# Priming of slot-free and progress semaphores across the projection, attention and output phases, with their wait thresholds shifted to match

A Trainium2 kernel in raw Bass, reviewed for correctness before it was run.

## The reference

~~~python
import numpy as np
import jax
import jax.numpy as jnp
def _softmax(x, axis=-1):
    return jax.nn.softmax(x, axis=axis)
def _gelu(x):
    return jax.nn.gelu(x, approximate=True)
def _silu(x):
    return jax.nn.silu(x)
def _sigmoid(x):
    return jax.nn.sigmoid(x)
def _layernorm(x, axis=-1, eps=1e-5):
    m = jnp.mean(x, axis=axis, keepdims=True)
    v = jnp.var(x, axis=axis, keepdims=True)
    return (x - m) / jnp.sqrt(v + eps)
def _scatter_add(tgt, idx, src, axis=0):
    return tgt.at[idx].add(src)
def _segment_sum(src, seg, n):
    return jax.ops.segment_sum(src, seg, n)
kernel_name = 'mk_adj_preln_d1_adj_1024_094b8a'
def setup_inputs(seed: int = 0):
    np.random.seed(seed)
    _w = jnp.asarray
    def _rec_inputs():
        import jax
        import jax.numpy as jnp
        _gk = jax.random.key(seed)
        x = -0.0002928 + 1 * jax.random.normal(jax.random.fold_in(_gk, 1), (4096, 1024), jnp.float32)
        _a = jax.random.bernoulli(jax.random.fold_in(_gk, 2), 0.00390625, (4096, 4096))
        _a = jnp.logical_or(_a, jnp.swapaxes(_a, -1, -2))
        _a = jnp.logical_or(_a, jnp.eye(4096, dtype=bool))
        _af = _a.astype(jnp.float32)
        adj = _af
        return x, adj
    x, adj = _rec_inputs()
    def _L0_gnn_setup():
        import jax, jax.numpy as jnp
        import numpy as np
        N = 4096
        D_IN = 1024
        H = 16
        DH = D_IN // H
        ALPHA = 0.2
        MASK_VAL = -65500.0
        key = jax.random.key(seed)
        ks = jax.random.split(key, 7)
        x = jax.random.normal(ks[0], (N, D_IN), dtype=jnp.float32)
        adj = jax.random.randint(ks[1], (N, N), 0, 2).astype(jnp.float32)
        s = 1.0 / np.sqrt(D_IN)
        W_seq = jax.random.normal(ks[2], (D_IN, D_IN), dtype=jnp.float32) * s
        a1 = jax.random.normal(ks[3], (DH,), dtype=jnp.float32) / np.sqrt(DH)
        a2 = jax.random.normal(ks[4], (DH,), dtype=jnp.float32) / np.sqrt(DH)
        W_out = jax.random.normal(ks[5], (D_IN, D_IN), dtype=jnp.float32) * s
        b_out = jax.random.normal(ks[6], (D_IN,), dtype=jnp.float32) * 0.01
        return {'x': x, 'adj': adj, 'W_seq': W_seq, 'a1': a1, 'a2': a2, 'W_out': W_out, 'b_out': b_out}
    _L0_gnn_all = _L0_gnn_setup()
    _L0_gnn_in = {k: v for k, v in _L0_gnn_all.items() if k in ('W_seq', 'a1', 'a2', 'W_out', 'b_out', )}
    del _L0_gnn_all
    return {
        "x": x,
        "adj": adj,
        "L0_gnn_W_seq": _L0_gnn_in["W_seq"],
        "L0_gnn_a1": _L0_gnn_in["a1"],
        "L0_gnn_a2": _L0_gnn_in["a2"],
        "L0_gnn_W_out": _L0_gnn_in["W_out"],
        "L0_gnn_b_out": _L0_gnn_in["b_out"],
    }
def reference(x, adj, L0_gnn_W_seq, L0_gnn_a1, L0_gnn_a2, L0_gnn_W_out, L0_gnn_b_out):
    import jax
    import jax.numpy as jnp
    def _L0_gnn_ref(x, adj, W_seq, a1, a2, W_out, b_out):
        import jax, jax.numpy as jnp
        import numpy as np
        N = 4096
        D_IN = 1024
        H = 16
        DH = D_IN // H
        ALPHA = 0.2
        MASK_VAL = -65500.0
        seq = (x @ W_seq).reshape(N, H, DH)
        score1 = jnp.einsum('nhd,d->hn', seq, a1)
        score2 = jnp.einsum('nhd,d->hn', seq, a2)
        scores = score1[:, :, None] + score2[:, None, :]
        scores = jax.nn.leaky_relu(scores, negative_slope=ALPHA)
        scores = scores + (1.0 - adj)[None, :, :] * MASK_VAL
        attn = jax.nn.softmax(scores, axis=-1)
        hidden = jnp.einsum('hij,jhd->ihd', attn, seq).reshape(N, D_IN)
        hidden = hidden @ W_out + b_out
        return jax.nn.elu(hidden)
    h = jnp.maximum(_layernorm(x, axis=-1), 0.0)
    x = x + _L0_gnn_ref(h, adj, L0_gnn_W_seq, L0_gnn_a1, L0_gnn_a2, L0_gnn_W_out, L0_gnn_b_out)
    return x
_drawn_inputs = setup_inputs
def setup_inputs(seed=0):
    import zlib
    import numpy as np
    out = dict(_drawn_inputs(seed))
    spreads = {}
    factors = {'L0_gnn_a1': 3.409, 'L0_gnn_b_out': 6.555}
    for name, (base, spread) in spreads.items():
        noise = np.random.default_rng([zlib.crc32(name.encode()), seed]).standard_normal(out[name].shape)
        drawn = base * np.exp(spread * noise) if base else spread * noise
        out[name] = jnp.asarray(drawn.astype(out[name].dtype))
    for name, factor in factors.items():
        out[name] = (out[name] * factor).astype(out[name].dtype)
    return out
~~~

## The kernel before

This version passed the check below.

~~~python
from contextlib import ExitStack
import concourse.bass as bass
from concourse import mybir
F32 = mybir.dt.float32
F16 = mybir.dt.float16
BF16 = mybir.dt.bfloat16
F8 = mybir.dt.float8e4
U8 = mybir.dt.uint8
I8 = mybir.dt.int8
U32 = mybir.dt.uint32
ALU = mybir.AluOpType
ACT = mybir.ActivationFunctionType
AX_X = mybir.AxisListType.X
RMAX = bass.bass_isa.ReduceOp.max
P = 128
ALPHA = 0.2
EPS = 1e-5
ONE_F8 = 0x38
LO_SCALE = 4096.0
E_SCALE = 64.0
def build(nc, x, adj, w_seq, a1, a2, w_out, b_out, out):
    N, D = x.shape
    DH = a1.shape[0]
    H = D // DH
    T = N // P
    K = D // P
    BANK = 512
    NY = D // BANK
    Q = 4
    QJ = T // Q
    IG = 8
    GI = IG * P
    NG = T // IG
    J = 4
    C = T // J
    M1_SLOTS, M0_SLOTS = 4, 2
    DC = DH + 1
    NV = 4 * DC
    QT = T // NG
    PK = 5 * T
    ON_DVE = (0, 3, 4, 5, 6, 7)
    assert T % IG == 0 and QT * NG == T and NV <= BANK
    seq_d = nc.dram_tensor("seq_by_head", (H, P, T, DH), F32, kind="Internal").ap()
    pack_d = nc.dram_tensor("pack_by_head", (H, P, PK), F32, kind="Internal").ap()
    arow_d = nc.dram_tensor("a_by_head", (H, N), F32, kind="Internal").ap()
    hid_d = nc.dram_tensor("hidden", (N, D), F32, kind="Internal").ap()
    def tools(ctx):
        return (lambda name, shape, dt: ctx.enter_context(nc.sbuf_tensor(name, shape, dt)),
                lambda name, shape, dt: ctx.enter_context(nc.psum_tensor(name, shape, dt)),
                lambda name: ctx.enter_context(nc.semaphore(name)))
    def identity(pool, tile, zeroed, made):
        pool.memset(tile[:], 0.0).then_inc(zeroed, 1)
        pool.wait_ge(zeroed, 1)
        pool.affine_select(out=tile[:], in_=tile[:], compare_op=ALU.not_equal, fill=1.0, base=0,
                           pattern=[[-1, P]], channel_multiplier=1).then_inc(made, 1)
    def project(adjT, A, B):
        with ExitStack() as ctx:
            sb, ps, sem = tools(ctx)
            w = sb("w_seq_sb", [P, K, D], F32)
            x_in = sb("x_in", [P, D], F32)
            xn = sb("xn", [P, D], F32)
            hT = sb("hT", [P, 2, K, P], F32)
            seq = sb("seq", [P, H, DH], F32)
            prod = sb("prod", [P, H, DH], F32)
            adj_in = sb("adj_in", [P, Q, QJ * P], F32)
            ident = sb("ident", [P, P], F32)
            ident16 = sb("ident16", [P, P], BF16)
            a12 = sb("a12", [P, 2, DH], F32)
            stats = sb("stats", [P, 2, 6], F32)
            mv = sb("mv", [P, 2], F32)
            var = sb("var", [P, 1], F32)
            std = sb("std", [P, 1], F32)
            rstd = sb("rstd", [P, 1], F32)
            xT_ps = ps("xT_ps", [P, K, P], F32)
            y_ps = ps("y_ps", [P, 2, D], F32)
            adj_ps = ps("adj_ps", [P, 2, QJ, P], BF16)
            w_loaded = sem("w_loaded")
            a12_loaded = sem("a12_loaded")
            x_loaded = sem("x_loaded")
            adj_loaded = [sem(f"adj_loaded{q}") for q in range(Q)]
            adj_turned = sem("adj_turned")
            adj_bank_free = sem("adj_bank_free")
            zeroed, zeroed16 = sem("zeroed"), sem("zeroed16")
            ident_made = sem("ident_made")
            stats_made = sem("stats_made")
            stats_seen = sem("stats_seen")
            mv_made = sem("mv_made")
            var_made = sem("var_made")
            std_made = sem("std_made")
            rstd_made = sem("rstd_made")
            xn_made = sem("xn_made")
            xT_done = sem("xT_done")
            hT_made = sem("hT_made")
            y_done = sem("y_done")
            seq_made = sem("seq_made")
            seq_stored = sem("seq_stored")
            prod_made = sem("prod_made")
            score_made = sem("score_made")
            block = ctx.enter_context(nc.Block())
            @block.sync
            def _(sp):
                sp.dma_start(x_in[:], x[0:P, :]).then_inc(x_loaded, 16)
                sp.dma_start(w[:], w_seq.rearrange("(k p) n -> p k n", p=P)).then_inc(w_loaded, 16)
                sp.dma_start(a12[:, 0, :], a1.partition_broadcast(P)).then_inc(a12_loaded, 16)
                sp.dma_start(a12[:, 1, :], a2.partition_broadcast(P)).then_inc(a12_loaded, 16)
                with sp.Fori(0, T) as t:
                    for q in range(Q):
                        sp.wait_ge(adj_turned, Q * t + q + 1)
                        sp.dma_start(adj_in[:, q, :], adj[bass.ts(t, P), q * QJ * P:(q + 1) * QJ * P]
                                     ).then_inc(adj_loaded[q], 16)
                        if q == 1:
                            sp.wait_ge(xn_made, t + 1)
                            sp.dma_start(x_in[:], x[bass.ts((t + 1) % T, P), :]).then_inc(x_loaded, 16)
            @block.gpsimd
            def _(pool):
                identity(pool, ident, zeroed, ident_made)
                identity(pool, ident16, zeroed16, ident_made)
            @block.vector
            def _(dve):
                def norm(t):
                    dve.wait_ge(x_loaded, 16 * (t + 1))
                    for n in range(2):
                        dve.bn_stats(stats[:, n, :], x_in[:, n * D // 2:(n + 1) * D // 2]).then_inc(stats_made, 1)
                    dve.wait_ge(stats_made, 2 * (t + 1))
                    dve.sem_inc(stats_seen, 1)
                    dve.wait_ge(xn_made, t)
                    dve.sem_inc(stats_seen, 1)
                    dve.bn_aggr(mv[:], stats[:]).then_inc(mv_made, 1)
                    dve.wait_ge(mv_made, t + 1)
                    dve.tensor_scalar(var[:], mv[:, 1:2], EPS, None, ALU.add).then_inc(var_made, 1)
                    dve.wait_ge(std_made, t + 1)
                    dve.reciprocal(rstd[:], std[:]).then_inc(rstd_made, 1)
                    dve.wait_ge(rstd_made, t + 1)
                    dve.wait_ge(xT_done, 2 * t)
                    dve.tensor_scalar(xn[:], x_in[:], mv[:, 0:1], rstd[:], ALU.subtract, ALU.mult
                                      ).then_inc(xn_made, 1)
                dve.sem_inc(seq_made, 2)
                norm(0)
                dve.wait_ge(a12_loaded, 32)
                with dve.Fori(0, T // 2) as tp:
                    for s in range(2):
                        t = 2 * tp + s
                        norm(t + 1)
                        dve.wait_ge(y_done, t + 3)
                        dve.wait_ge(seq_stored, 16 * t)
                        dve.tensor_copy(seq[:].rearrange("p h d -> p (h d)"), y_ps[:, s, :]).then_inc(seq_made, 1)
                        dve.wait_ge(seq_made, t + 3)
                        for n, S in enumerate((A, B)):
                            dve.wait_ge(score_made, 2 * t + n)
                            dve.tensor_tensor(prod[:], seq[:],
                                              a12[:, n:n + 1, :].to_broadcast([P, H, DH]), ALU.mult
                                              ).then_inc(prod_made, 1)
                            dve.wait_ge(prod_made, 2 * t + n + 1)
                            dve.tensor_reduce(S[:, bass.ds(t, 1), :], prod[:], AX_X, ALU.add
                                              ).then_inc(score_made, 1)
            @block.scalar
            def _(act):
                def root(t):
                    act.wait_ge(var_made, t + 1)
                    act.activation(std[:], var[:], ACT.Sqrt).then_inc(std_made, 1)
                def take_h(t, s):
                    act.wait_ge(y_done, t + 1)
                    for n in range(2):
                        act.wait_ge(xT_done, 2 * t + n + 1)
                        act.activation(hT[:, s, n * K // 2:(n + 1) * K // 2, :],
                                       xT_ps[:, n * K // 2:(n + 1) * K // 2, :], ACT.Relu
                                       ).then_inc(hT_made, 1)
                def take_adj(t, q):
                    act.wait_ge(adj_turned, Q * (t + 1) + q + 1)
                    act.activation(adjT[:, q * QJ:(q + 1) * QJ, bass.ts(t, P)], adj_ps[:, q % 2, :, :],
                                   ACT.Copy, scale=float(ONE_F8)).then_inc(adj_bank_free, 1)
                act.sem_inc(adj_bank_free, 2)
                root(0)
                take_h(0, 0)
                with act.Fori(0, T // 2) as tp:
                    for s in range(2):
                        t = 2 * tp + s
                        root(t + 1)
                        take_adj(t, 0)
                        take_adj(t, 1)
                        take_h(t + 1, 1 - s)
                        take_adj(t, 2)
                        take_adj(t, 3)
                        act.wait_ge(seq_made, t + 3)
                        act.dma_start(seq_d[:, :, bass.ds(t, 1), :].rearrange("h p t d -> p h (t d)"), seq[:]
                                      ).then_inc(seq_stored, 16)
                act.wait_ge(seq_stored, 16 * T)
            @block.tensor
            def _(pe):
                def turn_x(t):
                    pe.wait_ge(xn_made, t + 1)
                    pe.wait_ge(hT_made, 2 * t)
                    for k in range(K):
                        i = pe.transpose(xT_ps[:, k, :], xn[:, k * P:(k + 1) * P], ident[:])
                        if k % (K // 2) == K // 2 - 1:
                            i.then_inc(xT_done, 1)
                def turn_adj(t, q):
                    pe.wait_ge(adj_loaded[q], 16 * (t + 1))
                    pe.wait_ge(adj_bank_free, Q * t + q + 1)
                    upper = adj_in[:, q, :].bitcast(BF16).rearrange("p (j c two) -> p j c two", j=QJ, two=2)
                    for j in range(QJ):
                        i = pe.transpose(adj_ps[:, q % 2, j, :], upper[:, j, :, 1], ident16[:])
                    i.then_inc(adj_turned, 1)
                pe.sem_inc(y_done, 2)
                pe.sem_inc(adj_turned, Q)
                pe.wait_ge(ident_made, 2)
                turn_x(0)
                pe.wait_ge(w_loaded, 16)
                with pe.Fori(0, T // 2) as tp:
                    for s in range(2):
                        t = 2 * tp + s
                        turn_adj(t, 0)
                        turn_adj(t, 1)
                        pe.wait_ge(seq_made, t + 1)
                        for k in range(K):
                            if k % (K // 2) == 0:
                                pe.wait_ge(hT_made, 2 * t + 2 * k // K + 1)
                            if k == K // 2:
                                turn_x(t + 1)
                            for n in range(NY):
                                i = pe.matmul(y_ps[:, s, n * BANK:(n + 1) * BANK], hT[:, s, k, :],
                                              w[:, k, n * BANK:(n + 1) * BANK], start=k == 0, stop=k == K - 1)
                        i.then_inc(y_done, 1)
                        turn_adj(t, 2)
                        turn_adj(t, 3)
    def factors(A, B):
        with ExitStack() as ctx:
            sb, ps, sem = tools(ctx)
            ident = sb("ident_f", [P, P], F32)
            top = sb("top", [P, H], F32)
            bmax = sb("bmax", [P, H], F32)
            diff = sb("diff", [P, H, T], F32)
            z = sb("z", [P, H, T], F32)
            zlo = sb("zlo", [P, H, T], F32)
            zhi = sb("zhi", [P, H, T], F32)
            e = sb("e", [P, 2, H, T], F32)
            pack = sb("pack", [P, H, PK], F32)
            aT = sb("aT", [H, N], F32)
            aT_ps = ps("aT_ps", [P, 2, BANK], F32)
            zeroed, ident_made = sem("zeroed_f"), sem("ident_made_f")
            top_made, bmax_made = sem("top_made"), sem("bmax_made")
            args_made = sem("args_made")
            e_made, pack_made = sem("e_made"), sem("pack_made")
            aT_done, aT_taken = sem("aT_done"), sem("aT_taken")
            stored = sem("factors_stored")
            block = ctx.enter_context(nc.Block())
            @block.gpsimd
            def _(pool):
                identity(pool, ident, zeroed, ident_made)
                pool.wait_ge(top_made, 1)
                pool.partition_all_reduce(bmax[:], top[:], P, RMAX).then_inc(bmax_made, 1)
            @block.vector
            def _(dve):
                def heads_first(S):
                    return S[:].rearrange("p t h -> p h t")
                dve.tensor_reduce(top[:], heads_first(B), AX_X, ALU.max).then_inc(top_made, 1)
                dve.tensor_scalar(pack[:, :, 0:T], heads_first(B), -1.0, None, ALU.mult).then_inc(pack_made, 1)
                dve.wait_ge(bmax_made, 1)
                wide = bmax[:].unsqueeze(2).to_broadcast([P, H, T])
                dve.tensor_tensor(diff[:], heads_first(B), wide, ALU.subtract).then_inc(args_made, 1)
                dve.tensor_tensor(z[:], heads_first(A), wide, ALU.add).then_inc(args_made, 1)
                dve.wait_ge(args_made, 2)
                dve.tensor_scalar(zlo[:], z[:], 0.0, 1.0 - ALPHA, ALU.min, ALU.mult).then_inc(args_made, 1)
                dve.tensor_scalar(zhi[:], z[:], 0.0, ALPHA - 1.0, ALU.max, ALU.mult).then_inc(args_made, 1)
                dve.wait_ge(e_made, 2)
                for n in range(2):
                    dve.tensor_scalar(pack[:, :, (n + 1) * T:(n + 2) * T], e[:, n, :, :], E_SCALE * LO_SCALE,
                                      None, ALU.mult).then_inc(pack_made, 1)
            @block.tensor
            def _(pe):
                pe.wait_ge(ident_made, 1)
                for g in range(T // 4):
                    if g >= 2:
                        pe.wait_ge(aT_taken, g - 1)
                    for n in range(4):
                        i = pe.transpose(aT_ps[0:H, g % 2, n * P:(n + 1) * P], A[:, 4 * g + n, :], ident[:])
                    i.then_inc(aT_done, 1)
            @block.scalar
            def _(act):
                for g in range(T // 4):
                    act.wait_ge(aT_done, g + 1)
                    act.activation(aT[:, g * BANK:(g + 1) * BANK], aT_ps[0:H, g % 2, :], ACT.Copy
                                   ).then_inc(aT_taken, 1)
                act.wait_ge(args_made, 4)
                act.activation(e[:, 0], diff[:], ACT.Exp).then_inc(e_made, 1)
                act.activation(e[:, 1], diff[:], ACT.Exp, scale=ALPHA).then_inc(e_made, 1)
                F = pack[:, :, 3 * T:5 * T].rearrange("p h (t two) -> p h t two", two=2)
                act.activation(F[:, :, :, 0], zlo[:], ACT.Exp).then_inc(pack_made, 1)
                act.activation(F[:, :, :, 1], zhi[:], ACT.Exp).then_inc(pack_made, 1)
            @block.sync
            def _(sp):
                sp.wait_ge(aT_taken, T // 4)
                sp.dma_start(arow_d, aT[:]).then_inc(stored, 16)
                sp.wait_ge(pack_made, 5)
                sp.dma_start(pack_d.rearrange("h p c -> p h c"), pack[:]).then_inc(stored, 16)
                sp.wait_ge(stored, 32)
    def attend(adjT):
        with ExitStack() as ctx:
            sb, ps, sem = tools(ctx)
            arow = sb("arow", [P, 2, GI], F32)
            m1 = sb("m1", [P, M1_SLOTS, J, GI], F8)
            m0 = sb("m0", [P, M0_SLOTS, J, GI], F8)
            vals = sb("vals", [P, 2, T, 2, 2, DC], F16)
            pack = sb("pack_h", [P, 2, PK], F32)
            seq1 = sb("seq1", [P, QT, DC], F32)
            prod = sb("prod_v", [P, 2, QT, DC], F32)
            lo_part = sb("lo_part", [P, 2, 2, 2, DC], F32)
            side = sb("side", [P, IG, 2, DC], F32)
            both, hid = side[:, :, 0, :], side[:, :, 1, 0:DH]
            rden = sb("rden", [P, IG, 1], F32)
            acc = ps("acc", [P, IG, BANK], F32)
            pack_loaded = [sem(f"pack_loaded{n}") for n in range(2)]
            seq_loaded = sem("seq_loaded")
            arow_loaded = [sem(f"arow_loaded{n}") for n in range(2)]
            ones_made = sem("ones_made")
            prod_made = sem("prod_v_made")
            hi_made = sem("hi_made")
            vals_made = sem("vals_made")
            above_act = sem("above_act")
            above_dve = sem("above_dve")
            m1_made = sem("m1_made")
            m0_made = sem("m0_made")
            masks_used = sem("masks_used")
            waits_passed = sem("waits_passed")
            acc_done = sem("acc_done")
            lo_taken = sem("lo_taken")
            acc_free = sem("acc_free")
            sides_scaled = sem("sides_scaled")
            both_made = sem("both_made")
            rden_made = sem("rden_made")
            hid_made = sem("hid_made")
            hid_stored = sem("hid_stored")
            block = ctx.enter_context(nc.Block())
            def head(hp, s, ahead):
                return (2 * hp + s + ahead) % H
            @block.sync
            def _(sp):
                def load_seq(h, q):
                    sp.dma_start(seq1[:, :, 0:DH], seq_d[bass.ds(h, 1), :, q * QT:(q + 1) * QT, :]
                                 .rearrange("h p t d -> (h p) t d")).then_inc(seq_loaded, 16)
                def load_pack(h, slot):
                    sp.dma_start(pack[:, slot, :], pack_d[bass.ds(h, 1), :, :].rearrange("h p c -> (h p) c")
                                 ).then_inc(pack_loaded[slot], 16)
                def load_arow(h, g, slot):
                    sp.dma_start(arow[:, slot, :], arow_d[bass.ds(h, 1), g * GI:(g + 1) * GI]
                                 .rearrange("h n -> (h n)").partition_broadcast(P)).then_inc(arow_loaded[slot], 16)
                load_pack(0, 0)
                load_arow(0, 0, 0)
                for q in range(NG):
                    if q:
                        sp.wait_ge(prod_made, 2 * q)
                    load_seq(0, q)
                with sp.Fori(0, H // 2) as hp:
                    for s in range(2):
                        for g in range(NG):
                            n = (2 * hp + s) * NG + g
                            if g == 0:
                                sp.wait_ge(hid_made, n)
                                load_pack(head(hp, s, 1), 1 - s)
                            sp.wait_ge(m1_made, C * n)
                            load_arow(head(hp, s, (g + 1) // NG), (g + 1) % NG, (g + 1) % 2)
                            sp.wait_ge(prod_made, 2 * (n + NG))
                            load_seq(head(hp, s, 1), g)
                            sp.wait_ge(hid_made, n + 1)
                            sp.dma_start(hid_d[g * GI:(g + 1) * GI, :]
                                         .rearrange("(t p) c -> p t c", p=P)[:, :, bass.ts(2 * hp + s, DH)],
                                         hid).then_inc(hid_stored, 16)
                sp.wait_ge(hid_stored, 16 * H * NG)
                for slot in range(2):
                    sp.wait_ge(pack_loaded[slot], 16 * (H // 2 + 1 - slot))
                    sp.wait_ge(arow_loaded[slot], 16 * (H * NG // 2 + 1 - slot))
            @block.scalar
            def _(act):
                def compare(hp, s, g, c):
                    hs, gs = (s + (g // NG)) % 2, g % NG
                    grp = (2 * hp + s) * NG + g
                    n = grp * C + c
                    act.wait_ge(masks_used, n + 1)
                    if c == 0:
                        act.wait_ge(arow_loaded[gs % 2], 16 * ((2 * hp + s) * (NG // 2) + g // 2 + 1))
                    for j in range(J - (c in ON_DVE)):
                        i = act.activation(m1[:, c % M1_SLOTS, j, :].bitcast(I8), arow[:, gs % 2, :], ACT.Sign,
                                           bias=pack[:, hs, c * J + j:c * J + j + 1], scale=-1.0)
                    i.then_inc(above_act, 1)
                def hi(q, slot, qq, e):
                    act.wait_ge(prod_made, 2 * q + e + 1)
                    act.activation(vals[:, slot, qq * QT:(qq + 1) * QT, e, 0, :], prod[:, e, :, :], ACT.Copy,
                                   scale=1.0 / LO_SCALE).then_inc(hi_made, 1)
                act.wait_ge(pack_loaded[0], 16)
                act.sem_inc(acc_free, 4)
                for q in range(NG):
                    for e in range(2):
                        hi(q, 0, q, e)
                for c in range(C // 2):
                    compare(0, 0, 0, c)
                with act.Fori(0, H // 2) as hp:
                    for s in range(2):
                        for g in range(NG):
                            n = (2 * hp + s) * NG + g
                            for c in range(C // 2, C):
                                compare(hp, s, g, c)
                                if c in (C // 2 + 1, C // 2 + 2):
                                    if g == 0 and c == C // 2 + 1:
                                        act.wait_ge(masks_used, M1_SLOTS + C * n)
                                    hi(n + NG, 1 - s, g, c - C // 2 - 1)
                            if g == NG - 1:
                                act.wait_ge(pack_loaded[1 - s], 16 * (hp + 1 + s))
                            compare(hp, s, g + 1, 0)
                            compare(hp, s, g + 1, 1)
                            for p in range(IG // 2):
                                if p < IG // 2 - 1:
                                    act.wait_ge(acc_done, 3 * n + p + 1)
                                else:
                                    act.wait_ge(masks_used, M1_SLOTS + C * (n + 1))
                                act.wait_ge(acc_free, 4 * n + p + 3)
                                acc4 = acc[:, 2 * p:2 * p + 2, 0:NV].rearrange("p b (m x d) -> p b m x d", m=2, x=2)
                                act.activation(lo_part[:, p % 2], acc4[:, :, :, 1, :], ACT.Copy,
                                               scale=1.0 / LO_SCALE).then_inc(lo_taken, 1)
                            compare(hp, s, g + 1, 2)
                            compare(hp, s, g + 1, 3)
            @block.vector
            def _(dve):
                def compare(hp, s, g, c):
                    hs, gs = (s + (g // NG)) % 2, g % NG
                    n = ((2 * hp + s) * NG + g) * C + c
                    dve.wait_ge(masks_used, n + 1)
                    dve.wait_ge(arow_loaded[gs % 2], 16 * ((2 * hp + s) * (NG // 2) + g // 2 + 1))
                    dve.tensor_scalar(m1[:, c % M1_SLOTS, J - 1, :].bitcast(U8), arow[:, gs % 2, :],
                                      pack[:, hs, c * J + J - 1:c * J + J], 255.0, ALU.is_gt, ALU.mult
                                      ).then_inc(above_dve, 1)
                def adj_bits(g, c):
                    return adjT[:, c * J:(c + 1) * J, (g % NG) * GI:(g % NG + 1) * GI].bitcast(U32)
                def mask1(hp, s, g, c):
                    grp = (2 * hp + s) * NG + g
                    n = grp * C + c
                    if c in ON_DVE:
                        compare(hp, s, g, c)
                        dve.wait_ge(above_dve, grp * len(ON_DVE) + ON_DVE.index(c) + 1)
                    dve.wait_ge(above_act, n + 1)
                    m = m1[:, c % M1_SLOTS].bitcast(U32)
                    dve.tensor_tensor(m, m, adj_bits(g, c), ALU.bitwise_and).then_inc(m1_made, 1)
                def mask0(hp, s, g, c):
                    n = ((2 * hp + s) * NG + g) * C + c
                    dve.wait_ge(m1_made, n + 1)
                    dve.wait_ge(masks_used, n + 1 + M1_SLOTS - M0_SLOTS)
                    dve.tensor_tensor(m0[:, c % M0_SLOTS].bitcast(U32), m1[:, c % M1_SLOTS].bitcast(U32),
                                      adj_bits(g, c), ALU.bitwise_xor).then_inc(m0_made, 1)
                def prepare(q, slot, qq, e):
                    E = pack[:, slot, (e + 1) * T + qq * QT:(e + 1) * T + (qq + 1) * QT]
                    dve.wait_ge(seq_loaded, 16 * (q + 1))
                    if not isinstance(q, int) or q:
                        dve.wait_ge(vals_made, 2 * q + e - 1)
                    dve.tensor_tensor(prod[:, e], seq1[:], E.unsqueeze(2).to_broadcast([P, QT, DC]), ALU.mult
                                      ).then_inc(prod_made, 1)
                def lo(q, slot, qq, e):
                    v = vals[:, slot, qq * QT:(qq + 1) * QT, e]
                    dve.wait_ge(prod_made, 2 * q + e + 1)
                    dve.wait_ge(hi_made, 2 * q + e + 1)
                    dve.scalar_tensor_tensor(v[:, :, 1, :], v[:, :, 0, :], -LO_SCALE, prod[:, e], ALU.mult, ALU.add
                                             ).then_inc(vals_made, 1)
                def take(n, p):
                    acc4 = acc[:, 2 * p:2 * p + 2, 0:NV].rearrange("p b (m x d) -> p b m x d", m=2, x=2)
                    dve.wait_ge(lo_taken, 4 * n + p + 1)
                    dve.tensor_tensor(side[:, 2 * p:2 * p + 2], lo_part[:, p % 2], acc4[:, :, :, 0, :], ALU.add
                                      ).then_inc(acc_free, 1)
                dve.memset(seq1[:, :, DH:DC], 1.0).then_inc(ones_made, 1)
                dve.wait_ge(ones_made, 1)
                dve.wait_ge(pack_loaded[0], 16)
                for q in range(NG):
                    for e in range(2):
                        prepare(q, 0, q, e)
                    for e in range(2):
                        lo(q, 0, q, e)
                for c in range(C // 2):
                    mask1(0, 0, 0, c)
                    if c < M0_SLOTS:
                        mask0(0, 0, 0, c)
                for c in range(M0_SLOTS, C // 2):
                    mask0(0, 0, 0, c)
                with dve.Fori(0, H // 2) as hp:
                    for s in range(2):
                        for g in range(NG):
                            n = (2 * hp + s) * NG + g
                            if g == 0:
                                dve.wait_ge(pack_loaded[1 - s], 16 * (hp + 1 + s))
                            for k, c in enumerate(range(C // 2, C)):
                                mask1(hp, s, g, c)
                                if k == 0:
                                    prepare(n + NG, 1 - s, g, 0)
                                if k == 1:
                                    prepare(n + NG, 1 - s, g, 1)
                                mask0(hp, s, g, c)
                                if k == 2:
                                    lo(n + NG, 1 - s, g, 0)
                                if k == 3:
                                    lo(n + NG, 1 - s, g, 1)
                            mask1(hp, s, g + 1, 0)
                            mask0(hp, s, g + 1, 0)
                            mask1(hp, s, g + 1, 1)
                            dve.wait_ge(hid_stored, 16 * n)
                            for p in range(IG // 2):
                                take(n, p)
                            mask0(hp, s, g + 1, 1)
                            F = pack[:, s, 3 * T + 2 * IG * g:3 * T + 2 * IG * (g + 1)]
                            dve.wait_ge(acc_free, 4 * n + 8)
                            side_m = side[:].rearrange("p b m d -> p (b m) d")
                            dve.tensor_tensor(side_m, side_m, F.unsqueeze(2).to_broadcast([P, 2 * IG, DC]),
                                              ALU.mult).then_inc(sides_scaled, 1)
                            mask1(hp, s, g + 1, 2)
                            dve.wait_ge(sides_scaled, n + 1)
                            dve.tensor_tensor(both, side[:, :, 0, :], side[:, :, 1, :], ALU.add
                                              ).then_inc(both_made, 1)
                            mask0(hp, s, g + 1, 2)
                            dve.wait_ge(both_made, n + 1)
                            dve.reciprocal(rden[:], both[:, :, DH:DC]).then_inc(rden_made, 1)
                            mask1(hp, s, g + 1, 3)
                            dve.wait_ge(rden_made, n + 1)
                            dve.tensor_tensor(hid, both[:, :, 0:DH], rden[:].to_broadcast([P, IG, DH]), ALU.mult
                                              ).then_inc(hid_made, 1)
                            mask0(hp, s, g + 1, 3)
            @block.tensor
            def _(pe):
                pe.sem_inc(masks_used, M1_SLOTS)
                with pe.Fori(0, H // 2) as hp:
                    for s in range(2):
                        with pe.Fori(0, NG) as g:
                            n = (2 * hp + s) * NG + g
                            pe.wait_ge(vals_made, 2 * NG * (2 * hp + s + 1))
                            for c in range(C):
                                pe.wait_ge(m0_made, C * n + c + 1)
                                pe.sem_inc(waits_passed, 1)
                                for j in range(J):
                                    v = vals[:, s, c * J + j].rearrange("p m x d -> p m (x d)")
                                    first, last = c == 0 and j == 0, c == C - 1 and j == J - 1
                                    for t in range(IG):
                                        if first and t % 2 == 0:
                                            pe.wait_ge(acc_free, 4 * n + t // 2 + 1)
                                            pe.sem_inc(waits_passed, 1)
                                        for m, mask in enumerate((m1, m0)):
                                            slot = c % (M0_SLOTS if m else M1_SLOTS)
                                            i = pe.matmul(acc[:, t, m * 2 * DC:(m + 1) * 2 * DC],
                                                          mask[:, slot, j, t * P:(t + 1) * P], v[:, m, :],
                                                          start=first and m == 0, stop=last and m == 1,
                                                          skip_group_check=True)
                                        if last and t % 2 == 1 and t < IG - 1:
                                            i.then_inc(acc_done, 1)
                                i.then_inc(masks_used, 1)
                pe.wait_ge(masks_used, M1_SLOTS + C * NG * H)
                pe.sem_inc(masks_used, C // 2)
    def output():
        with ExitStack() as ctx:
            sb, ps, sem = tools(ctx)
            w = sb("w_out_sb", [P, K, D], F32)
            h_in = sb("h_in", [P, 2, D], F32)
            x_in = sb("x_in_o", [P, 2, D], F32)
            bias = sb("bias", [P, D], F32)
            ident = sb("ident_o", [P, P], F32)
            hT = sb("hT_o", [P, 2, K, P], F32)
            y = sb("y", [P, D], F32)
            low = sb("low", [P, D], F32)
            ex = sb("ex", [P, 2, D], F32)
            high = sb("high", [P, D], F32)
            res = sb("res", [P, 2, D], F32)
            hT_ps = ps("hT_ps", [P, K, P], F32)
            y_ps = ps("y_ps_o", [P, 2, D], F32)
            w_loaded, bias_loaded = sem("w_out_loaded"), sem("bias_loaded")
            h_loaded = [sem(f"h_loaded{n}") for n in range(2)]
            x_loaded = [sem(f"x_loaded_o{n}") for n in range(2)]
            zeroed, ident_made = sem("zeroed_o"), sem("ident_made_o")
            turned = sem("turned")
            hT_made = sem("hT_made_o")
            y_done = sem("y_done_o")
            y_taken = sem("y_taken")
            low_made, ex_made, high_made = sem("low_made"), sem("ex_made"), sem("high_made")
            res_made = sem("res_made")
            out_stored = [sem(f"out_stored{n}") for n in range(2)]
            block = ctx.enter_context(nc.Block())
            @block.sync
            def _(sp):
                def load_h(t, s):
                    sp.wait_ge(turned, 2 * t + 2)
                    sp.dma_start(h_in[:, s, :], hid_d[bass.ts(t % T, P), :]).then_inc(h_loaded[s], 16)
                load_h(0, 0)
                sp.dma_start(w[:], w_out.rearrange("(k p) n -> p k n", p=P)).then_inc(w_loaded, 16)
                sp.dma_start(bias[:], b_out.partition_broadcast(P)).then_inc(bias_loaded, 16)
                with sp.Fori(0, T // 2) as tp:
                    for s in range(2):
                        t = 2 * tp + s
                        load_h(t + 1, 1 - s)
                        sp.wait_ge(res_made, t + 1)
                        sp.dma_start(x_in[:, s, :], x[bass.ts(t, P), :]).then_inc(x_loaded[s], 16)
            @block.gpsimd
            def _(pool):
                identity(pool, ident, zeroed, ident_made)
            @block.tensor
            def _(pe):
                def turn(t, s):
                    pe.wait_ge(h_loaded[s], 16 * (t // 2 + 1))
                    pe.wait_ge(hT_made, 2 * t)
                    for k in range(K):
                        i = pe.transpose(hT_ps[:, k, :], h_in[:, s, k * P:(k + 1) * P], ident[:])
                        if k % (K // 2) == K // 2 - 1:
                            i.then_inc(turned, 1)
                pe.sem_inc(turned, 4)
                pe.sem_inc(y_done, 2)
                pe.wait_ge(ident_made, 1)
                turn(0, 0)
                pe.wait_ge(w_loaded, 16)
                with pe.Fori(0, T // 2) as tp:
                    for s in range(2):
                        t = 2 * tp + s
                        pe.wait_ge(y_taken, t + 1)
                        for k in range(K):
                            if k % (K // 2) == 0:
                                pe.wait_ge(hT_made, 2 * t + 2 * k // K + 1)
                            if k == K // 2:
                                turn(t + 1, 1 - s)
                            for n in range(NY):
                                i = pe.matmul(y_ps[:, s, n * BANK:(n + 1) * BANK], hT[:, s, k, :],
                                              w[:, k, n * BANK:(n + 1) * BANK], start=k == 0, stop=k == K - 1)
                        i.then_inc(y_done, 1)
            @block.scalar
            def _(act):
                def take_h(t, s):
                    act.wait_ge(y_done, t + 1)
                    for n in range(2):
                        act.wait_ge(turned, 2 * t + n + 5)
                        act.activation(hT[:, s, n * K // 2:(n + 1) * K // 2, :],
                                       hT_ps[:, n * K // 2:(n + 1) * K // 2, :], ACT.Copy).then_inc(hT_made, 1)
                take_h(0, 0)
                with act.Fori(0, T // 2) as tp:
                    for s in range(2):
                        t = 2 * tp + s
                        take_h(t + 1, 1 - s)
                        act.wait_ge(low_made, t + 1)
                        act.activation(ex[:, s, :], low[:], ACT.Exp).then_inc(ex_made, 1)
                        act.wait_ge(res_made, t + 3)
                        act.dma_start(out[bass.ts(t, P), :], res[:, s, :]).then_inc(out_stored[s], 16)
                for n in range(2):
                    act.wait_ge(out_stored[n], 16 * T // 2)
            @block.vector
            def _(dve):
                dve.sem_inc(y_taken, 2)
                dve.sem_inc(res_made, 2)
                dve.wait_ge(bias_loaded, 16)
                with dve.Fori(0, T // 2) as tp:
                    for s in range(2):
                        t = 2 * tp + s
                        dve.wait_ge(y_done, t + 3)
                        dve.tensor_tensor(y[:], y_ps[:, s, :], bias[:], ALU.add).then_inc(y_taken, 1)
                        dve.wait_ge(y_taken, t + 3)
                        dve.tensor_scalar(low[:], y[:], 0.0, None, ALU.min).then_inc(low_made, 1)
                        dve.wait_ge(x_loaded[s], 16 * (tp + 1))
                        dve.wait_ge(res_made, t + 2)
                        dve.scalar_tensor_tensor(high[:], y[:], 0.0, x_in[:, s, :], ALU.max, ALU.add
                                                 ).then_inc(high_made, 1)
                        dve.wait_ge(ex_made, t + 1)
                        dve.wait_ge(high_made, t + 1)
                        dve.wait_ge(out_stored[s], 16 * tp)
                        dve.scalar_tensor_tensor(res[:, s, :], ex[:, s, :], -1.0, high[:], ALU.add, ALU.add
                                                 ).then_inc(res_made, 1)
    with ExitStack() as ctx:
        adjT = ctx.enter_context(nc.sbuf_tensor("adjT", [P, T, N], U8))
        with ExitStack() as inner:
            A = inner.enter_context(nc.sbuf_tensor("A", [P, T, H], F32))
            B = inner.enter_context(nc.sbuf_tensor("B", [P, T, H], F32))
            project(adjT, A, B)
            factors(A, B)
        attend(adjT)
    output()
_INS = ["x", "adj", "L0_gnn_W_seq", "L0_gnn_a1", "L0_gnn_a2", "L0_gnn_W_out", "L0_gnn_b_out"]
def kernel(**inputs):
    import numpy as _np
    import concourse.bacc as _bacc
    from concourse import mybir as _mybir
    from concourse.bass_utils import run_bass_kernel_spmd as _run
    nc = _bacc.Bacc("TRN2", target_bir_lowering=False, num_devices=1)
    arrays, args = {}, []
    for name in _INS:
        a = _np.ascontiguousarray(inputs[name])
        arrays[f"in_{name}"] = a
        args.append(nc.dram_tensor(f"in_{name}", a.shape, _mybir.dt.from_np(a.dtype), kind="ExternalInput").ap())
    out = nc.dram_tensor("out_0", inputs["x"].shape, _mybir.dt.float32, kind="ExternalOutput").ap()
    build(nc, *args, out)
    r = _run(nc, [arrays], core_ids=[0])
    return r.results[0]["out_0"]
~~~

## The change

Several waits had a threshold of zero on the first trip, so they named no increment at all. The new version gives each of these semaphores a starting credit, added once by an engine ahead of its loop, and raises every wait on that semaphore by the same amount. Compute semaphores get a credit of one or two, and semaphores counted by DMAs get 16. Data flow, buffers and instruction order within each engine stay as they were.

~~~diff
--- before.py
+++ after.py
@@ -108,9 +108,9 @@
                         sp.wait_ge(adj_turned, Q * t + q + 1)
                         sp.dma_start(adj_in[:, q, :], adj[bass.ts(t, P), q * QJ * P:(q + 1) * QJ * P]
                                      ).then_inc(adj_loaded[q], 16)
                         if q == 1:
-                            sp.wait_ge(xn_made, t + 1)
+                            sp.wait_ge(xn_made, t + 2)
                             sp.dma_start(x_in[:], x[bass.ts((t + 1) % T, P), :]).then_inc(x_loaded, 16)
             @block.gpsimd
             def _(pool):
                 identity(pool, ident, zeroed, ident_made)
@@ -122,32 +122,34 @@
                     for n in range(2):
                         dve.bn_stats(stats[:, n, :], x_in[:, n * D // 2:(n + 1) * D // 2]).then_inc(stats_made, 1)
                     dve.wait_ge(stats_made, 2 * (t + 1))
                     dve.sem_inc(stats_seen, 1)
-                    dve.wait_ge(xn_made, t)
+                    dve.wait_ge(xn_made, t + 1)
                     dve.sem_inc(stats_seen, 1)
                     dve.bn_aggr(mv[:], stats[:]).then_inc(mv_made, 1)
                     dve.wait_ge(mv_made, t + 1)
                     dve.tensor_scalar(var[:], mv[:, 1:2], EPS, None, ALU.add).then_inc(var_made, 1)
                     dve.wait_ge(std_made, t + 1)
                     dve.reciprocal(rstd[:], std[:]).then_inc(rstd_made, 1)
                     dve.wait_ge(rstd_made, t + 1)
-                    dve.wait_ge(xT_done, 2 * t)
+                    dve.wait_ge(xT_done, 2 * t + 1)
                     dve.tensor_scalar(xn[:], x_in[:], mv[:, 0:1], rstd[:], ALU.subtract, ALU.mult
                                       ).then_inc(xn_made, 1)
                 dve.sem_inc(seq_made, 2)
+                dve.sem_inc(xn_made, 1)
+                dve.sem_inc(score_made, 1)
                 norm(0)
                 dve.wait_ge(a12_loaded, 32)
                 with dve.Fori(0, T // 2) as tp:
                     for s in range(2):
                         t = 2 * tp + s
                         norm(t + 1)
                         dve.wait_ge(y_done, t + 3)
-                        dve.wait_ge(seq_stored, 16 * t)
+                        dve.wait_ge(seq_stored, 16 * (t + 1))
                         dve.tensor_copy(seq[:].rearrange("p h d -> p (h d)"), y_ps[:, s, :]).then_inc(seq_made, 1)
                         dve.wait_ge(seq_made, t + 3)
                         for n, S in enumerate((A, B)):
-                            dve.wait_ge(score_made, 2 * t + n)
+                            dve.wait_ge(score_made, 2 * t + n + 1)
                             dve.tensor_tensor(prod[:], seq[:],
                                               a12[:, n:n + 1, :].to_broadcast([P, H, DH]), ALU.mult
                                               ).then_inc(prod_made, 1)
                             dve.wait_ge(prod_made, 2 * t + n + 1)
@@ -160,17 +162,19 @@
                     act.activation(std[:], var[:], ACT.Sqrt).then_inc(std_made, 1)
                 def take_h(t, s):
                     act.wait_ge(y_done, t + 1)
                     for n in range(2):
-                        act.wait_ge(xT_done, 2 * t + n + 1)
+                        act.wait_ge(xT_done, 2 * t + n + 2)
                         act.activation(hT[:, s, n * K // 2:(n + 1) * K // 2, :],
                                        xT_ps[:, n * K // 2:(n + 1) * K // 2, :], ACT.Relu
                                        ).then_inc(hT_made, 1)
                 def take_adj(t, q):
                     act.wait_ge(adj_turned, Q * (t + 1) + q + 1)
                     act.activation(adjT[:, q * QJ:(q + 1) * QJ, bass.ts(t, P)], adj_ps[:, q % 2, :, :],
                                    ACT.Copy, scale=float(ONE_F8)).then_inc(adj_bank_free, 1)
                 act.sem_inc(adj_bank_free, 2)
+                act.sem_inc(hT_made, 2)
+                act.sem_inc(seq_stored, 16)
                 root(0)
                 take_h(0, 0)
                 with act.Fori(0, T // 2) as tp:
                     for s in range(2):
@@ -183,14 +187,14 @@
                         take_adj(t, 3)
                         act.wait_ge(seq_made, t + 3)
                         act.dma_start(seq_d[:, :, bass.ds(t, 1), :].rearrange("h p t d -> p h (t d)"), seq[:]
                                       ).then_inc(seq_stored, 16)
-                act.wait_ge(seq_stored, 16 * T)
+                act.wait_ge(seq_stored, 16 * (T + 1))
             @block.tensor
             def _(pe):
                 def turn_x(t):
-                    pe.wait_ge(xn_made, t + 1)
-                    pe.wait_ge(hT_made, 2 * t)
+                    pe.wait_ge(xn_made, t + 2)
+                    pe.wait_ge(hT_made, 2 * t + 2)
                     for k in range(K):
                         i = pe.transpose(xT_ps[:, k, :], xn[:, k * P:(k + 1) * P], ident[:])
                         if k % (K // 2) == K // 2 - 1:
                             i.then_inc(xT_done, 1)
@@ -202,8 +206,9 @@
                         i = pe.transpose(adj_ps[:, q % 2, j, :], upper[:, j, :, 1], ident16[:])
                     i.then_inc(adj_turned, 1)
                 pe.sem_inc(y_done, 2)
                 pe.sem_inc(adj_turned, Q)
+                pe.sem_inc(xT_done, 1)
                 pe.wait_ge(ident_made, 2)
                 turn_x(0)
                 pe.wait_ge(w_loaded, 16)
                 with pe.Fori(0, T // 2) as tp:
@@ -213,9 +218,9 @@
                         turn_adj(t, 1)
                         pe.wait_ge(seq_made, t + 1)
                         for k in range(K):
                             if k % (K // 2) == 0:
-                                pe.wait_ge(hT_made, 2 * t + 2 * k // K + 1)
+                                pe.wait_ge(hT_made, 2 * t + 2 * k // K + 3)
                             if k == K // 2:
                                 turn_x(t + 1)
                             for n in range(NY):
                                 i = pe.matmul(y_ps[:, s, n * BANK:(n + 1) * BANK], hT[:, s, k, :],
@@ -343,8 +348,9 @@
                                  ).then_inc(pack_loaded[slot], 16)
                 def load_arow(h, g, slot):
                     sp.dma_start(arow[:, slot, :], arow_d[bass.ds(h, 1), g * GI:(g + 1) * GI]
                                  .rearrange("h n -> (h n)").partition_broadcast(P)).then_inc(arow_loaded[slot], 16)
+                sp.sem_inc(hid_stored, 16)
                 load_pack(0, 0)
                 load_arow(0, 0, 0)
                 for q in range(NG):
                     if q:
@@ -354,19 +360,19 @@
                     for s in range(2):
                         for g in range(NG):
                             n = (2 * hp + s) * NG + g
                             if g == 0:
-                                sp.wait_ge(hid_made, n)
+                                sp.wait_ge(hid_made, n + 1)
                                 load_pack(head(hp, s, 1), 1 - s)
-                            sp.wait_ge(m1_made, C * n)
+                            sp.wait_ge(m1_made, C * n + 1)
                             load_arow(head(hp, s, (g + 1) // NG), (g + 1) % NG, (g + 1) % 2)
                             sp.wait_ge(prod_made, 2 * (n + NG))
                             load_seq(head(hp, s, 1), g)
-                            sp.wait_ge(hid_made, n + 1)
+                            sp.wait_ge(hid_made, n + 2)
                             sp.dma_start(hid_d[g * GI:(g + 1) * GI, :]
                                          .rearrange("(t p) c -> p t c", p=P)[:, :, bass.ts(2 * hp + s, DH)],
                                          hid).then_inc(hid_stored, 16)
-                sp.wait_ge(hid_stored, 16 * H * NG)
+                sp.wait_ge(hid_stored, 16 * (H * NG + 1))
                 for slot in range(2):
                     sp.wait_ge(pack_loaded[slot], 16 * (H // 2 + 1 - slot))
                     sp.wait_ge(arow_loaded[slot], 16 * (H * NG // 2 + 1 - slot))
             @block.scalar
@@ -440,9 +446,9 @@
                     m = m1[:, c % M1_SLOTS].bitcast(U32)
                     dve.tensor_tensor(m, m, adj_bits(g, c), ALU.bitwise_and).then_inc(m1_made, 1)
                 def mask0(hp, s, g, c):
                     n = ((2 * hp + s) * NG + g) * C + c
-                    dve.wait_ge(m1_made, n + 1)
+                    dve.wait_ge(m1_made, n + 2)
                     dve.wait_ge(masks_used, n + 1 + M1_SLOTS - M0_SLOTS)
                     dve.tensor_tensor(m0[:, c % M0_SLOTS].bitcast(U32), m1[:, c % M1_SLOTS].bitcast(U32),
                                       adj_bits(g, c), ALU.bitwise_xor).then_inc(m0_made, 1)
                 def prepare(q, slot, qq, e):
@@ -462,8 +468,10 @@
                     acc4 = acc[:, 2 * p:2 * p + 2, 0:NV].rearrange("p b (m x d) -> p b m x d", m=2, x=2)
                     dve.wait_ge(lo_taken, 4 * n + p + 1)
                     dve.tensor_tensor(side[:, 2 * p:2 * p + 2], lo_part[:, p % 2], acc4[:, :, :, 0, :], ALU.add
                                       ).then_inc(acc_free, 1)
+                dve.sem_inc(m1_made, 1)
+                dve.sem_inc(hid_made, 1)
                 dve.memset(seq1[:, :, DH:DC], 1.0).then_inc(ones_made, 1)
                 dve.wait_ge(ones_made, 1)
                 dve.wait_ge(pack_loaded[0], 16)
                 for q in range(NG):
@@ -496,9 +504,9 @@
                                     lo(n + NG, 1 - s, g, 1)
                             mask1(hp, s, g + 1, 0)
                             mask0(hp, s, g + 1, 0)
                             mask1(hp, s, g + 1, 1)
-                            dve.wait_ge(hid_stored, 16 * n)
+                            dve.wait_ge(hid_stored, 16 * (n + 1))
                             for p in range(IG // 2):
                                 take(n, p)
                             mask0(hp, s, g + 1, 1)
                             F = pack[:, s, 3 * T + 2 * IG * g:3 * T + 2 * IG * (g + 1)]
@@ -595,9 +603,9 @@
             @block.tensor
             def _(pe):
                 def turn(t, s):
                     pe.wait_ge(h_loaded[s], 16 * (t // 2 + 1))
-                    pe.wait_ge(hT_made, 2 * t)
+                    pe.wait_ge(hT_made, 2 * t + 2)
                     for k in range(K):
                         i = pe.transpose(hT_ps[:, k, :], h_in[:, s, k * P:(k + 1) * P], ident[:])
                         if k % (K // 2) == K // 2 - 1:
                             i.then_inc(turned, 1)
@@ -611,9 +619,9 @@
                         t = 2 * tp + s
                         pe.wait_ge(y_taken, t + 1)
                         for k in range(K):
                             if k % (K // 2) == 0:
-                                pe.wait_ge(hT_made, 2 * t + 2 * k // K + 1)
+                                pe.wait_ge(hT_made, 2 * t + 2 * k // K + 3)
                             if k == K // 2:
                                 turn(t + 1, 1 - s)
                             for n in range(NY):
                                 i = pe.matmul(y_ps[:, s, n * BANK:(n + 1) * BANK], hT[:, s, k, :],
@@ -626,8 +634,11 @@
                     for n in range(2):
                         act.wait_ge(turned, 2 * t + n + 5)
                         act.activation(hT[:, s, n * K // 2:(n + 1) * K // 2, :],
                                        hT_ps[:, n * K // 2:(n + 1) * K // 2, :], ACT.Copy).then_inc(hT_made, 1)
+                act.sem_inc(hT_made, 2)
+                for n in range(2):
+                    act.sem_inc(out_stored[n], 16)
                 take_h(0, 0)
                 with act.Fori(0, T // 2) as tp:
                     for s in range(2):
                         t = 2 * tp + s
@@ -636,9 +647,9 @@
                         act.activation(ex[:, s, :], low[:], ACT.Exp).then_inc(ex_made, 1)
                         act.wait_ge(res_made, t + 3)
                         act.dma_start(out[bass.ts(t, P), :], res[:, s, :]).then_inc(out_stored[s], 16)
                 for n in range(2):
-                    act.wait_ge(out_stored[n], 16 * T // 2)
+                    act.wait_ge(out_stored[n], 16 * (T // 2 + 1))
             @block.vector
             def _(dve):
                 dve.sem_inc(y_taken, 2)
                 dve.sem_inc(res_made, 2)
@@ -655,9 +666,9 @@
                         dve.scalar_tensor_tensor(high[:], y[:], 0.0, x_in[:, s, :], ALU.max, ALU.add
                                                  ).then_inc(high_made, 1)
                         dve.wait_ge(ex_made, t + 1)
                         dve.wait_ge(high_made, t + 1)
-                        dve.wait_ge(out_stored[s], 16 * tp)
+                        dve.wait_ge(out_stored[s], 16 * (tp + 1))
                         dve.scalar_tensor_tensor(res[:, s, :], ex[:, s, :], -1.0, high[:], ALU.add, ALU.add
                                                  ).then_inc(res_made, 1)
     with ExitStack() as ctx:
         adjT = ctx.enter_context(nc.sbuf_tensor("adjT", [P, T, N], U8))
~~~

## The check

The check is the build for the chip, then a run in the instruction-level simulator with its race detector on. The run must end, and the outputs must be finite and agree with the reference within bounds. The ways it can end:

A. it passes
B. a data race: two accesses to the same memory (SBUF, PSUM or DRAM) that nothing orders, a PSUM bank conflict among them
C. a semaphore race: a wait that different increments can meet, or an increment or clear that is not ordered with a wait and can change what the wait sees
D. deadlock or hang: instructions wait on each other for ever, whether the build finds the cycle, the simulator stops, or the run times out
E. NaN or inf turns up in an output or on the way
F. wrong values: finite, but they differ from the reference by more than the check allows
G. a read of memory that was never written or still holds another tile's data, or an access out of bounds
H. the build refuses the kernel: no space, an operand or instruction that the hardware rules do not allow, or a check of the builder such as low-precision accumulation
I. the chip stops the program with an error

## The review, before the run

The edit moves only semaphore counts. The main risks are a wait left unshifted, a credit that arrives too late, and a credit that mixes badly with other increments.

**Projection counts**
- `xn_made` (+1 on DVE): the waits are SP `t + 2`, DVE `t + 1` and PE `t + 2`. All three are shifted, and there are no others. The credit precedes `norm(0)`, which now waits for 1.
- `xT_done` (+1 on PE, ahead of `ident_made`): DVE waits `2 * t + 1` and ACT waits `2 * t + n + 2`. `norm(0)` needs 1, which is the credit. `take_h(0, 0)` first needs 2, the credit plus the first half of the transposes.
- `hT_made` (+2 on ACT): `turn_x` waits `2 * t + 2`, and the matmul waits `2 * t + 2 * k // K + 3`. With K = 8 the matmul thresholds are 2t+3 at k=0 and 2t+4 at k=4. `turn_x(t + 1)` needs 2t+4, so `take_h(t)` has finished reading `xT_ps`, as before.
- `score_made` (+1): its only waits are on DVE, now `2 * t + n + 1`.
- `seq_stored` (+16 on ACT): DVE waits `16 * (t + 1)`. The final wait is `16 * (T + 1)` = 528, which is 16 + 32·16.

**Attention counts** (C = 8, NG = 4, H = 16)
- `m1_made` (+1 on DVE): `mask0` waits `n + 2` and SP waits `C * n + 1`. Reloading an `arow` slot still requires all 8 chunks of every group before n.
- `hid_made` (+1 on DVE): SP waits `n + 1` before `load_pack` and `n + 2` before the store. `hid` is therefore complete when the DMA reads it.
- `hid_stored` (+16 on SP): DVE waits `16 * (n + 1)` before `take` rewrites `side`. The final wait is 16·65 = 1040, the credit plus 64 stores.

**Output counts**
- `hT_made` (+2): `turn` and the matmul are both shifted by 2.
- `out_stored[n]` (+16 each): DVE waits `16 * (tp + 1)`. The final wait is 16·17, for 16 stores per slot plus the credit.

**Deadlock**
Each credit stands before its engine's first blocking wait, or at least before any wait that depends on it. PE adds `xT_done` before waiting on `ident_made`. ACT adds `hT_made` and `seq_stored` before `root(0)`. SP adds `hid_stored` before its first load, and DVE adds `m1_made` and `hid_made` before its first wait. No cycle arises at trip 0.

**Which increments can meet a wait**
Each credit comes from the engine that also makes, or issues the DMA that makes, every later increment. It therefore precedes them in one stream.
- The first `seq` DMA follows `seq_made >= 3`, which follows the DVE wait on `seq_stored >= 16`. Only the credit can meet that wait.
- `hid_stored` is gated by `hid_made`, and `out_stored` by `res_made`, in the same way.
- SP may find `m1_made` already past 1, but all of its increments come from DVE in order. The existing `adj_turned` credit has the same shape: PE may reach 5 while SP is still waiting for 2.

**Buffers and values**
`x_in`, `xn`, `hT`, `seq`, `prod`, `side`, `m0`, `m1` and `res` keep the same relative distances between writer and reader. PSUM banks, access patterns, dtypes and arithmetic are untouched. Credits are added once, outside the loops.

**Least trusted place**
The credits on semaphores that DMAs count, such as `act.sem_inc(seq_stored, 16)`, deserve the least trust. The Trainium skill's page "DMA: Bandwidth & Descriptors" advises dedicating a semaphore to DMA and having it at 0 at first DMA use. These start at 16. The value stays a multiple of 16, and no DMA is in flight on the semaphore when the credit lands, so counting remains exact. A strict builder or simulator check could still object. Nothing shown says one exists.

Chances: A 85%, B 2%, C 5%, D 2%, E 0.5%, F 1%, G 0.5%, H 3.5%, I 0.5%.

Forecast: A

## The result

The version passed the check.

## Which parts matter

Each of these was run through the same check:

- the change without its part at lines 112 to 138 (from `sp.wait_ge(xn_made, t + 1)`) of the kernel before: deadlocked ("DeadlockException: Deadlock detected! / simulate(): machine quiescent with 8 timeline(s) still parked — deadlock: /   core 0 I-168: parked on SemWait { wait: SyncWait { sync_type: semaphore, id: 116, ant_name: Some("std_made"), wait_mode: sem_ge_reg, wait_value: None, wait_reg: Some("DVE_tmp_149") }, receive_overhead_ns: 7 }")
- the change without its part at lines 187 to 217 (from `act.wait_ge(seq_stored, 16 * T)`) of the kernel before: produced NaN or inf ("NonfiniteError: xT_ps has 65536 nan elements, 100%")
- the change without its part at lines 347 to 368 (from `load_pack(0, 0)`) of the kernel before: read memory that it had not written, or went out of bounds ("RuntimeError: Attempt to read data for sbuf tensor side (id: 42) accessed memory that's potentially conflicting with /   - adj_in (line 48, ")

## Why

The version holds because each credit and its shifted waits cancel. A semaphore that starts c higher and is waited on c higher leaves the same instruction waiting for the same real increment. Each credit is added once, ahead of the loops, by the engine that also makes the later increments or issues the DMAs that make them.

**`xn`, `xT_ps` and `hT` in the projection.** `turn_x(0)` waits `pe.wait_ge(xn_made, t + 2)`, which is 2: one credit and the increment that ends `norm(0)`. `take_h(0, 0)` first waits for 2 on `xT_done`: one credit and the first half of the transposes. `hT_made` starts at 2, so the matmul thresholds `2 * t + 2 * k // K + 3` are 3 and 4 on trip 0, at k = 0 and k = 4. They name the two halves that ACT really writes.

The run without the part at lines 187 to 217 shows what an unshifted reader does. DVE still adds the credit to `xn_made`, but the turn waits for only 1, so the credit alone meets it. PE can transpose `xn` before `norm(0)` writes it. That part also holds the `xT_done` credit, so in this run `norm(0)`'s write to `xn` even waits for PE's first half of the transposes. The tool reported "xT_ps has 65536 nan elements, 100%". That count is 128 × 4 × 128, half of `xT_ps`, the size of one `take_h` read.

**Missing credits.** The part at lines 112 to 138 holds the credits for `xn_made` and `score_made`. In code order without it:
- DVE runs `norm(0)`, then enters its loop. On t = 0 it calls `norm(1)`, which waits for `std_made` at 2 and only later adds the second `xn_made`.
- ACT runs `root(0)`, then `take_h(0, 0)`, then in its loop `root(1)`, which makes that second `std_made`.
- PE runs `turn_x(0)`, which needs `xn_made` at 2, before it enters its loop.

DVE waits for ACT's `root(1)`. ACT stands in `take_h(0, 0)` waiting for PE's transposes. PE waits for DVE's second `xn_made`. The deadlock message shows the `std_made` wait in a register, which fits. Of the 8 parked timelines, the message as printed shows one. In that run the `score_made` wait of 1 would also lack its credit, but DVE stops before it.

**`side` and `hid` in attention.** SP waits `sp.wait_ge(hid_made, n + 2)` before the store, which is the credit and n + 1 finished groups. DVE waits `dve.wait_ge(hid_stored, 16 * (n + 1))` before `take` overwrites `side`.

Without the part at lines 347 to 368, SP waits for only 1 on the first group, and DVE's credit meets it. The earlier `prod_made` wait needs 8, which the preparation before the loop supplies. The store can therefore read `side` before its first write (the part also holds the `hid_stored` credit, so DVE's first `take` even waits for that store), and the simulator refused a read of `side` as conflicting with `adj_in`.

**Final waits.** `16 * (T + 1)` is 528, `16 * (H * NG + 1)` is 1040 and `16 * (T // 2 + 1)` is 272. Each is the credit plus every store, so the last store still has to land.

**Not run.** No single-part run covers `mask0`'s `n + 2`, the ACT credits of the projection, the DVE credits of the attention phase, or the output phase. By the code, `n + 1` in `mask0` would be met one chunk early, and the XOR would no longer wait for its own chunk's AND. The full pass covers these places only as written. No run moved a credit to another engine or placed one later.

## On a chip

The simulator pass does not settle `seq_stored`, `hid_stored` and `out_stored`, which hold 16 when their first DMA increments them. The Trainium skill's page "DMA: Bandwidth & Descriptors" says a DMA semaphore must be 0 at first DMA use; nothing shown runs a primed one on a chip.

## The review in hindsight

The review forecast a pass and was right. The deciding step was its listing of every wait on each credited semaphore, for example "All three are shifted, and there are no others" for `xn_made`, followed by first-trip values. The runs with parts left out fail where that listing would have found a mismatch: an uncredited `xn_made` against a turn that needs 2, and a credited `xn_made` or `hid_made` against a wait that needs only 1.

Its second sound step was "Each credit comes from the engine that also makes, or issues the DMA that makes, every later increment." Together with the gating of the first DMA, this closed the semaphore race.

It named the credits on DMA-counted semaphores as the least trusted place and said that nothing shown proved an objection. The check raised none, so that doubt remains only for the chip. The output phase was covered more thinly: "`turn` and the matmul are both shifted by 2" gives no first-trip numbers, though the lines bear it out.

## What to carry to other kernels

When a semaphore is given a starting credit, list every wait on it across all engines and shift each by the same amount, the final drain waits included. The runs show both failures: a shifted wait without its credit deadlocked, and a credit with an unshifted reader led to NaN or to a read of memory not yet written, in runs that also left out another credit. Work out trip 0 with real numbers, because there the credit alone may meet a wait meant for data. Before priming a semaphore that DMAs increment, note that the skill asks for 0 at first DMA use.
